# A change to a kernel

A Trainium2 kernel in Tile. Each change is traced through the code before it is run; then its result is given, and at the end why.

## The kernel

This version passes the check below. Parts that the changes do not touch are left out, as marked.

~~~python
import math
from contextlib import ExitStack
from types import SimpleNamespace
import numpy as np
import concourse.bass as bass
import concourse.tile as tile
from concourse import bass_isa, mybir
from concourse._compat import with_exitstack
from concourse.masks import make_identity
F32 = mybir.dt.float32
BF16 = mybir.dt.bfloat16
F32R = mybir.dt.float32r
I32 = mybir.dt.int32
U8 = mybir.dt.uint8
AF = mybir.ActivationFunctionType
ALU = mybir.AluOpType
AX = mybir.AxisListType
PSUM = bass.MemoryType.PSUM
P = 128
B, S, SK, D = 8, 256, 512, 128
H, DH = 16, 8
NT = B * S // P
NEG = -1.0e30
VW = DH + 1
# ... lines 25 to 41 left out
def _rope_tables():
    ar = np.arange(0, DH, 2, dtype=np.float32)
    theta = (np.float32(1.0) / (np.power(np.float32(10000.0), ar) / np.float32(DH))).astype(np.float32)
    at = (np.arange(B, dtype=np.float32)[:, None] * theta[None, :]).astype(np.float32)
    cos, sin = np.cos(at), np.sin(at)
    one = np.concatenate([cos, cos, -sin, sin], -1).astype(np.float32)
# ... lines 48 to 53 left out
def _weights(a):
# ... lines 55 to 101 left out
    fill = lambda m: np.concatenate([m.reshape(32, -1), np.zeros((96, m.size // 32), np.float32)], 0)
# ... lines 103 to 122 left out
def _pack(inputs):
    w = _weights(inputs)
    arrays, at = {}, {}
    for layer, mats in w.items():
# ... lines 127 to 139 left out
def _norm(E, b, engine=None):
    nc = E.nc
    st = E.ln.tile([P, 2, 6], F32, name="ln_st")
    mv = E.ln.tile([P, 2, 2], F32, name="ln_mv")
    for q in range(2):
        nc.vector.bn_stats(st[:, q, :], E.x[:, 2 * b + q, :])
        nc.vector.bn_aggr(mv[:, q, :], st[:, q, :])
    rstd = E.ln.tile([P, 2], F32, name="ln_rstd")
    nc.gpsimd.tensor_scalar(rstd, mv[:, :, 1], EPS, None, ALU.add)
    nc.gpsimd.tensor_tensor(rstd, rstd, E.neg_half[:, :2], ALU.pow)
    z = E.ln.tile([P, 2, D], F32, name="ln_z")
    for q in range(2):
        (engine or nc.vector).tensor_scalar(
            z[:, q, :], E.x[:, 2 * b + q, :], mv[:, q, 0:1], rstd[:, q : q + 1], ALU.subtract, ALU.mult
        )
    return z
def _normed(E, b, z, psum, turn_over=None):
    ps = psum.tile([P, 2, D], F32, tag="g", name="ln_ps")
    for q in range(2):
        if turn_over:
            turn_over(ps[:, q, :], z[:, q, :])
        else:
            E.nc.tensor.transpose(ps[:, q, :], z[:, q, :], E.ident)
    E.nc.scalar.copy(E.xt(b), ps.rearrange("p q t -> p (q t)"))
def _layer_norm(E, b, psum):
    _normed(E, b, _norm(E, b), psum)
def _pipeline(n, first, second, lag=1):
    for i in range(n + lag):
        if i < n:
            first(i)
        if i >= lag:
# ... lines 171 to 270 stand in the diff
            self.v.append(one.tile([P, SK // P, H * VW + 32 - VW], F32, name=f"mh_v{i}"))
            self.k.append(one.tile([P, H // 2, SK], F32R, name=f"mh_k{i}"))
            self.q.append(one.tile([P, H, S], F32R, name=f"mh_q{i}"))
        self.made = 0
    def fills(self):
        fill = self.E.nc.gpsimd.memset
        for q, k, v in zip(self.q, self.k, self.v):
            yield lambda k=k: fill(k[64:, :, :].bitcast(F32), 0.0)
# ... lines 279 to 285 stand in the diff
    def begin(self, layer, keys, bias=True):
        E, nc, W = self.E, self.E.nc, self.E.w(layer)
        self.layer, self.keys, self.bias = layer, keys, bias
        self.n = keys(0).shape[1]
        self.ready = {}
        if bias:
            ps = self.g.tile([P, D], F32, tag="g", name="mh_bps")
            bvt = self.one.tile([P, D], F32, tag="bvt", name="mh_bvt")
            nc.gpsimd.tensor_copy(bvt, W("bv").to_broadcast([P, D]))
            nc.tensor.matmul(ps, bvt, W("wo"), start=True, stop=True)
            self.row = self.one.tile([P, D], F32, tag="row", name="mh_row")
            nc.vector.tensor_tensor(self.row, ps, W("bo"), ALU.add)
    def steps(self, b):
        E, nc, W, n = self.E, self.E.nc, self.E.w(self.layer), self.n
        i, at = self.made % 2, n * (self.made // 2 % (SK // n))
        q, k = self.q.pop(0), self.k[i][:, :, at : at + n]
        self.q.append(q)
        v = self.v[i][:, at // P : (at + n) // P, :]
        self.made += 1
        got = {}
        def project(what, src, m):
            ps = self.g.tile([P, m], F32, tag="g", name=f"mh_{what}ps")
            self.mm(ps, W("w" + what), src, start=True, stop=True)
            full = self.one.tile([P, m], F32, tag=f"{what}f", name=f"mh_{what}f")
            nc.scalar.activation(full, ps, AF.Identity, bias=W("b" + what))
            parts = self.one.tile([P, 2, m], F32R, tag=f"{what}p", name=f"mh_{what}p")
            nc.gpsimd.tensor_copy(parts[:, 0, :], full)
            nc.gpsimd.tensor_tensor(parts[:, 1, :], full, parts[:, 0, :], ALU.subtract)
            got[what] = parts.bitcast(F32)
        def spread_k(j):
            to = k[:64, :, :].bitcast(F32).rearrange("(a j) s n -> j a s n", j=4)
            nc.sync.dma_start(to[j], got["k"][:, (0, 1, 0, 1)[j], :])
        def spread_q(r, j):
            to = q[32 * r : 32 * r + 32, r::2, :].bitcast(F32).rearrange("(d j) s n -> j d s n", j=4)
            nc.sync.dma_start(to[j], got["q"][64 * r : 64 * r + 64, (0, 0, 1, 1)[j], :])
        def values():
            ps = self.g.tile([P, n // P, D], F32, tag="g", name="mh_vps")
            for c in range(n // P):
                self.mm(ps[:, c, :], self.keys(b)[:, c * P : c * P + P], W("wv"), start=True, stop=True)
            to = v[:, :, : H * VW].rearrange("p k (h d) -> p k h d", d=VW)
            nc.scalar.copy(to[:, :, :, :DH], ps.rearrange("p k (h d) -> p k h d", d=DH))
        def rest():
            if self.bias:
                E.pre_add(b, self.row)
            self.ready[b] = SimpleNamespace(q=q, k=k, v=v)
        two = lambda f, g: lambda: (f(), g())
        spread = [lambda j=j: spread_k(j) for j in range(4)]
        spread += [lambda r=r, j=j: spread_q(r, j) for j in range(4) for r in range(2)]
        early = [lambda: project("k", self.keys(b), n), lambda: project("q", E.xt(b), S), rest]
        return early, [two(*spread[i : i + 2]) for i in range(0, 12, 2)], values
    def mm(self, *a, **kw):
        return self.E.tc.keep_in_program_order(self.E.nc.tensor.matmul(*a, **kw))
    def turn_over(self, out, in_):
        return self.E.tc.keep_in_program_order(self.E.nc.tensor.transpose(out, in_, self.E.ident))
    def first(self):
# ... lines 341 to 359 stand in the diff
    now = [0]
    def later(steps, f):
        todo.setdefault(now[0] + steps, []).append(f)
    units, extras = {}, {}
    def maxima(t):
        b, h = divmod(t, H)
        if h == 0 and key_bias:
            extras[b] = key_bias(b)
        if h % 4 == 0:
            u = units[t // 4] = SimpleNamespace(r=ready[b], es={}, extra=extras.get(b))
            u.nm = sm.tile([P, 2, 4], F32, name="mh_nm")
        u = units[t // 4]
        q, k = u.r.q[:TOP, h, :], u.r.k[:TOP, h // 2, :]
        def lowest(at, scores, lowered):
            rest = wk.tile([P, S if causal else n], BF16, name="mh_rest")
            nc.vector.tensor_tensor_reduce(
                rest[:, : scores.shape[1]], scores, lowered, -1.0, -FLOOR, ALU.add, ALU.min, accum_out=at
            )
        col = slice(h % 4, h % 4 + 1)
        if causal:
            ps = ps_a.tile([P, 3 * P], F32, tag="a", name="mh_sps")
            mm(ps[:, :P], q[:, :P], k[:, :P], start=True, stop=True, skip_group_check=True)
            mm(ps[:, P:], q[:, P:], k, start=True, stop=True, skip_group_check=True)
            by = (u.extra or E.causal)[0].rearrange("p i k -> p (i k)")
# ... lines 384 to 386 left out
        for c in range(2):
            ps = ps_a.tile([P, n], F32, tag="a", name="mh_sps")
            mm(ps, q[:, c * P : c * P + P], k, start=True, stop=True, skip_group_check=True)
            if mask is not None:
                lowest(u.nm[:, c, col], ps, mask[0][:, c, :])
            else:
                nc.vector.tensor_reduce(u.nm[:, c, col], ps, AX.X, ALU.max, negate=True)
    def turn(i):
        u = units[i]
        nm = u.nm
        hi = sm.tile([P, 2, 4], F32R, name="mh_hi")
        nc.gpsimd.tensor_copy(hi, nm)
        u.nx = sm.tile([P, 2, 2, 4], F32, name="mh_nx")
        nc.gpsimd.tensor_copy(u.nx[:, :, 0, :], hi)
        nc.gpsimd.tensor_tensor(u.nx[:, :, 1, :], nm, hi, ALU.subtract)
    def turned(i):
        u = units[i]
# ... lines 404 to 458 stand in the diff
            mm(ps[:, c, :], E.xt(b)[:, c * P : c * P + P], W("wg"), start=True, stop=True)
        gates[b] = gp.tile([P, 2, D], F32, name="mh_gates")
        nc.vector.tensor_tensor(gates[b], ps, W("bg").unsqueeze(1).to_broadcast([P, 2, D]), ALU.add)
        nc.scalar.activation(gates[b], gates[b], AF.Sigmoid)
    def combine(i):
        u = units.pop(i)
        b, u4 = divmod(i, 4)
        ops = ps_a.tile([P, S], F32, tag="a", name="mh_ops")
        for kt in range(nk):
            for r in range(4):
                moving = u.es[r, kt]
                at = (4 * u4 + r) * VW
                mm(
                    ops[32 * r : 32 * r + 32, S - moving.shape[1] :], u.r.v[:, kt, at : at + 32], moving,
                    start=kt == 0, stop=kt == nk - 1,
                )
        if u4 % 2 == 0:
            osbs[b] = wk.tile([P, 2, S], F32, name="mh_osb")
        nc.scalar.copy(osbs[b][:, u4 % 2, :], ops)
        if u4 % 2:
            later(slow, lambda: divide(b, u4 // 2))
    def divide(b, s2):
        if s2 == 0:
            outs[b] = wk.tile([P, 2, 4, 4, DH], F32, name="mh_o")
        osb = osbs.pop(b)
        ps = pg.tile([P, 2, 2, 4, 32], F32, tag="g", name="mh_otps")
# ... lines 485 to 493 left out
        for q in range(2):
            nc.vector.tensor_tensor(
                outs[b][:, q, 2 * s2 : 2 * s2 + 2, :, :], ps[:, q, :, :, :DH],
                rs[:, q, :, :].unsqueeze(3).to_broadcast([P, 2, 4, DH]), ALU.mult,
            )
        if s2:
            if gate:
                o = outs[b].rearrange("p q s r d -> p q (s r d)")
                nc.gpsimd.tensor_tensor(o, o, gates.pop(b), ALU.mult)
            later(2 * slow, lambda: finish(b))
    def finish(b):
        o = outs.pop(b).rearrange("p q s r d -> p q (s r d)")
        ps = pg.tile([P, 2, P], F32, tag="g", name="mh_ctps")
        for q in range(2):
            turn_over(ps[:, q, :], o[:, q, :])
        ot = wk.tile([P, 2, P], F32, name="mh_ot")
        nc.scalar.copy(ot, ps)
        later(slow, lambda: project_out(b, ot))
    def project_out(b, ot):
        ps = pg.tile([P, 2, D], F32, tag="g", name="mh_yps")
        for q in range(2):
            mm(ps[:, q, :], ot[:, q, :], W("wo"), start=True, stop=True)
        E.add(b, ps)
        z = _norm(E, b, nc.gpsimd)
# ... lines 518 to 523 stand in the diff
        now[0] = t
        b, h = divmod(t, H)
# ... lines 526 to 543 stand in the diff
            exps(t - lag)
        c = t - lag - 4
        if c % 4 == 0 and 0 <= c < H * B:
            combine(c // 4)
        for f in todo.pop(t, ()):
            f()
# ... lines 550 to 583 stand in the diff
        rt = rp.tile([P, B * 2], I32, name="km_rt")
        nc.sync.dma_start(rt, E.ins["key_mask_t"])
        nc.gpsimd.tensor_scalar(kt.rearrange("p b i -> p (b i)"), rt, 0.0, NEG, ALU.is_equal, ALU.mult)
    cq = pool.tile([P, 3, P], F32, name="km_cq")
    ck = pool.tile([P, 3, P], F32, name="km_ck")
    for c, pattern, cm in ((cq, -1, 1), (ck, 1, -1)):
        nc.gpsimd.memset(c, 0.0)
        for i in (0, 2):
            nc.gpsimd.affine_select(
                out=c[:, i, :], in_=c[:, i, :], compare_op=ALU.is_ge, fill=NEG, base=0,
                pattern=[[pattern, P]], channel_multiplier=cm,
            )
    def key_bias(b):
        mq = mk.tile([P, 3, P], BF16, name="km_q")
        nc.gpsimd.tensor_tensor(mq[:, 0:2, :], cq[:, 0:2, :], kb[:, b, 0:1, :].to_broadcast([P, 2, P]), ALU.add)
        nc.gpsimd.tensor_tensor(mq[:, 2, :], cq[:, 2, :], kb[:, b, 1, :], ALU.add)
        mt = mk.tile([P, 3, P], BF16, name="km_k")
        nc.gpsimd.tensor_scalar(mt[:, 0:2, :], ck[:, 0:2, :], kt[:, b, 0:1], None, ALU.add)
        nc.gpsimd.tensor_scalar(mt[:, 2, :], ck[:, 2, :], kt[:, b, 1:2], None, ALU.add)
        return mq, mt
    return key_bias
def _l3_xattn(E, ctx):
    _heads_attention(E, ctx, causal=True, key_bias=E.key_bias, gate=True)
def _top2(E, pool, v, n, before):
    nc = E.nc
    shape = [P, NT, n, n]
# ... lines 610 to 612 left out
    flat = eq.rearrange("p t a b -> p t (a b)")
# ... lines 614 to 621 left out
def _l0_ffn(E, ctx, pg):
    nc, W = E.nc, E.w("L0_ffn")
    wk = ctx.enter_context(E.tc.tile_pool(name="moe", bufs=2, side="right"))
# ... lines 625 to 627 left out
    with E.tc.tile_pool(name="moe1", bufs=1, side="right") as one:
        ps = pg.tile([P, NT, NE], F32, tag="g", name="moe_rps")
# ... lines 630 to 651 left out
    def up(g, e):
        xt = E.xt2(g)
# ... lines 654 to 665 left out
        ps = pg.tile([P, 4, D], F32, tag="g", name="moe_dps")
# ... lines 667 to 680 left out
    def unit(g):
        acts = {}
        def first(e):
# ... lines 684 to 686 left out
def _l1_attn(E, ctx, pg):
    nc, W = E.nc, E.w("L1_attn")
    one = ctx.enter_context(E.tc.tile_pool(name="ra1", bufs=1, side="right"))
    wk = ctx.enter_context(E.tc.tile_pool(name="ra", bufs=2, side="right"))
    pp = ctx.enter_context(E.tc.tile_pool(name="rap", bufs=3, side="right"))
    scale = DH ** -0.5
# ... lines 693 to 695 left out
    def row(i):
# ... lines 697 to 703 left out
        raw = qk[:, :, i, :].rearrange("p q (h d) -> p q h d", d=DH)
# ... lines 705 to 724 left out
        nc.scalar.activation(sc, sc, AF.Exp, scale=scale)
# ... lines 726 to 745 left out
def _l1_xattn(E, ctx, pg):
    nc, W = E.nc, E.w("L1_xattn")
    wk = ctx.enter_context(E.tc.tile_pool(name="xa", bufs=2, side="right"))
    pe = ctx.enter_context(E.tc.tile_pool(name="xae", bufs=4, side="right"))
    scale = D ** -0.5
    st = {}
    def weigh(b):
        ps = pg.tile([P, S], F32, tag="g", name="xa_qps")
        nc.tensor.matmul(ps, W("wq"), E.xt(b), start=True, stop=True)
        qt = wk.tile([P, S], F32, name="xa_q")
        nc.scalar.activation(qt, ps, AF.Identity, bias=W("bq"))
        ps = pg.tile([P, SK], F32, tag="g", name="xa_kps")
        nc.tensor.matmul(ps, W("wk"), E.keys(b), start=True, stop=True)
        kt = wk.tile([P, SK], F32, name="xa_k")
        nc.scalar.activation(kt, ps, AF.Identity, bias=W("bk"))
        es = []
        for q in range(2):
# ... lines 763 to 768 left out
            sm = pe.tile([P, 1], F32, name="xa_sm")
# ... lines 770 to 772 left out
        ps = pg.tile([P, 4, D], F32, tag="g", name="xa_vps")
# ... lines 774 to 777 left out
        st[b] = es, v
    def apply(b):
        es, v = st.pop(b)
        for q, (e, sm) in enumerate(es):
# ... lines 782 to 793 left out
def _l1_ffn(E, ctx, pg):
    nc, W = E.nc, E.w("L1_ffn")
    one = ctx.enter_context(E.tc.tile_pool(name="rk1", bufs=1, side="right"))
    wk = ctx.enter_context(E.tc.tile_pool(name="rk", bufs=2, side="right"))
# ... lines 798 to 808 left out
    def channels(g):
        mr, mk = mixed.pop((g, 0)), mixed.pop((g, 1))
        ps = pg.tile([P, 512], F32, tag="g", name="rk_kps")
        nc.tensor.matmul(ps, W("wk"), mk, start=True, stop=True)
# ... lines 813 to 815 left out
        ps = pg.tile([P, 4, D], F32, tag="g", name="rk_rps")
# ... lines 817 to 820 left out
        ps = pg.tile([P, 4, D], F32, tag="g", name="rk_ops")
# ... lines 822 to 831 left out
def _l2_attn(E, ctx, pg):
    nc, W = E.nc, E.w("L2_attn")
    wk = ctx.enter_context(E.tc.tile_pool(name="fa", bufs=2))
    scale = DH ** -0.5
    NO = len(OFFS)
    heads = lambda a: a.rearrange("p (h d) -> p h d", d=DH)
    st = {}
    def weigh(t):
        b, half = divmod(t, 2)
        at = slice(half * P, half * P + P)
# ... lines 842 to 845 left out
        ps = pg.tile([P, D], F32, tag="g", name="fa_qps")
# ... lines 847 to 874 left out
        nc.scalar.activation(a, a, AF.Exp, scale=scale)
# ... lines 876 to 880 left out
        st[t] = v[:, :no, :]
# ... lines 882 to 885 left out
        ps = pg.tile([P, P], F32, tag="g", name="fa_tps")
# ... lines 887 to 889 left out
        ps = pg.tile([P, D], F32, tag="g", name="fa_yps")
        nc.tensor.matmul(ps, ot, W("wo"), start=True, stop=True)
# ... lines 892 to 894 left out
    return lambda g: _pipeline(4, lambda i: weigh(4 * g + i), lambda i: apply(4 * g + i))
def _middle(E, names):
    with ExitStack() as last, ExitStack() as scope, ExitStack() as early:
        banks = lambda to, name, bufs, side="left": to.enter_context(
            E.tc.tile_pool(name=name, bufs=bufs, space=PSUM, side=side)
        )
        E.mid_ln = banks(last, "mid_ln", 1)
        mid = banks(scope, "mid_pg", 4, "right")
        moe = banks(early, "moe_pg", 3) if "L0_ffn" in names else None
        units = {}
        for n in names:
            if n != "L2_attn":
                units[n] = MIDDLE[n](E, scope, moe if n == "L0_ffn" else mid)
        for s in range(len(names) + 3):
            for k in reversed(range(len(names))):
                if not 0 <= s - k < 4:
                    continue
                if names[k] == "L2_attn":
                    if s == k:
                        early.close()
                        units["L2_attn"] = _l2_attn(E, last, banks(last, "fa_pg", 3))
                    if s == k + 3:
                        scope.close()
                        E.draining()
                units[names[k]](s - k)
def _l2_ffn(E, ctx):
# ... lines 921 to 927 stand in the diff
        n, w = to.shape[0], to.shape[1]
        u = t[:n, :w]
        engine.tensor_scalar(u, of, inv, 127.0, ALU.mult, ALU.min)
        engine.tensor_scalar(u, u, -128.0, ROUND, ALU.max, ALU.add)
        engine.tensor_scalar(to, u, -ROUND, None, ALU.add)
    def inverse(name, s, n=P):
        inv = one.tile([P, s.shape[1]], F32, name=name)
        nc.vector.reciprocal(inv[:n, :], s[:n, :])
        return inv
    def transposed(to, of):
        n, w = of.shape
        ps = pg.tile([P, P], F32, tag="g", name="qf_tps")
        nc.tensor.transpose(ps[:w, :n], of, E.ident[:n, :n])
        nc.vector.tensor_copy(to, ps[:w, :n])
    wq, ws = {}, {}
    for name in ("gate", "up"):
        s = one.tile([P, 3], F32, name=f"qf_s_{name}")
        wt = one.tile([P, 3, P], BF16, name=f"qf_w_{name}")
        for c, n in IC:
            src = W(name)[:n, c * P : c * P + P]
            nc.vector.tensor_reduce(s[:n, c : c + 1], src, AX.X, ALU.max, apply_absolute_value=True)
# ... lines 949 to 965 left out
    ps = pg.tile([P, P], F32, tag="g", name="qf_srow")
    nc.tensor.matmul(ps, E.ones, diag, start=True, stop=True)
# ... lines 968 to 987 left out
        for to, s in ((sg, ws["gate"]), (su, ws["up"])):
# ... lines 989 to 992 left out
    for g in range(4):
# ... lines 994 to 996 left out
        for c, n in IC:
            pgate = pg.tile([P, 512], F32, tag="g", name="qf_gps")
            nc.tensor.matmul(pgate[:n, :], wq["gate"][:, c, :n], xq, start=True, stop=True)
# ... lines 1000 to 1002 left out
            nc.scalar.activation(si[:n, :], pgate[:n, :], AF.Silu, scale=sg[:n, c : c + 1])
            o = h[:n, c, g, :]
            nc.vector.scalar_tensor_tensor(o, pup[:n, :], su[:n, c : c + 1], si[:n, :], ALU.mult, ALU.mult)
            nc.vector.tensor_reduce(hm[:n, 3 * g + c : 3 * g + c + 1], o, AX.X, ALU.max, apply_absolute_value=True)
# ... lines 1007 to 1009 left out
    for g in range(4):
# ... lines 1011 to 1013 left out
        ps = pg.tile([P, 4, D], F32, tag="g", name="qf_dps")
# ... lines 1015 to 1020 left out
        nc.vector.tensor_tensor(y, ps, srow.unsqueeze(1).to_broadcast([P, 4, D]), ALU.mult)
        for b in range(2):
            E.add(2 * g + b, y[:, 2 * b : 2 * b + 2, :])
            _layer_norm(E, 2 * g + b, pg)
        if g == 0:
            E.draining()
def _l3_ffn(E, ctx):
    nc, W = E.nc, E.w("L3_ffn")
# ... lines 1029 to 1035 stand in the diff
        nc.vector.tensor_scalar(w, W("qw")[:, i * D : i * D + D].bitcast(I32), 1.0 / 7.5, -1.0, ALU.mult, ALU.add)
        w3 = w.rearrange("p (g e) -> p g e", e=16)
        sc = W("scales")[:, i * 8 : i * 8 + 8].unsqueeze(2).to_broadcast([P, 8, 16])
        nc.vector.tensor_tensor(w3, w3, sc, ALU.mult)
        ps = pg.tile([P, D], F32, tag="g", name="lf_wps")
        nc.tensor.matmul(ps, w, E.ident, start=True, stop=False)
        nc.tensor.matmul(
            ps, W("la")[:32, i * D : i * D + D], W("lb")[:32, i * D : i * D + D], start=False, stop=True
        )
        nc.scalar.copy(weff[:, i, :], ps)
    flat = lambda v: v.rearrange("p b t -> p (b t)")
    two = lambda v: v.rearrange("p (b t) -> p b t", b=2)
    h = [E.xt2(g) for g in range(4)]
    def narrow(blk, g):
        ps = pg.tile([P, 4, D], F32, tag="g", name="lf_yps")
# ... lines 1051 to 1055 left out
        nc.vector.tensor_tensor(z, ps, row.unsqueeze(1).to_broadcast([P, 4, D]), ALU.add)
        st = wk.tile([P, 4, 6], F32, name="lf_st")
        mv = wk.tile([P, 4, 2], F32, name="lf_mv")
        for t in range(4):
            nc.vector.bn_stats(st[:, t, :], z[:, t, :])
            nc.vector.bn_aggr(mv[:, t, :], st[:, t, :])
# ... lines 1062 to 1069 left out
    def widen(blk, g):
        ps = pg.tile([P, 512], F32, tag="g", name="lf_zps")
# ... lines 1072 to 1074 left out
        nc.scalar.activation(
            a, ps, AF.Gelu, bias=W("beta")[:, blk : blk + 1], scale=W("gamma")[:, blk : blk + 1]
        )
        ps = pg.tile([P, 512], F32, tag="g", name="lf_ops")
        nc.tensor.matmul(ps, weff[:, 2 * blk + 1, :], a, start=True, stop=True)
        new = hp.tile([P, 2, S], F32, name="lf_h")
# ... lines 1081 to 1083 left out
    def leave(g):
        ps = pg.tile([P, 4, D], F32, tag="g", name="lf_tps")
        for t in range(4):
            nc.tensor.transpose(ps[:, t, :], flat(h[g])[:, t * P : t * P + P], E.ident)
# ... lines 1088 to 1095 left out
            leave(g)
    _pipeline(12, lambda i: narrow(*divmod(i, 4)), second, lag=2)
HEADS = {
    "L0_xattn": lambda E: E.heads.begin("L0_xattn", E.keys),
    "L2_xattn": lambda E: E.heads.begin("L2_xattn", E.keys),
    "L3_attn": lambda E: E.heads.begin("L3_attn", E.xt),
# ... lines 1102 to 1108 stand in the diff
    "L0_ffn": _l0_ffn, "L1_attn": _l1_attn, "L1_xattn": _l1_xattn, "L1_ffn": _l1_ffn, "L2_attn": _l2_attn,
}
@with_exitstack
def kernel_body(ctx: ExitStack, tc: tile.TileContext, ins, at, out, layers=ALL):
    nc = tc.nc
    const = ctx.enter_context(tc.tile_pool(name="const", bufs=1))
    E = SimpleNamespace(nc=nc, tc=tc, ins=ins)
    E.ln = ctx.enter_context(tc.tile_pool(name="ln", bufs=3))
    E.x = const.tile([P, NT, D], F32, name="x")
# ... lines 1118 to 1140 stand in the diff
    E.keys = lambda b: ctx_t[:, b * SK : (b + 1) * SK]
    E.ident = const.tile([P, P], F32, name="ident")
    make_identity(nc, E.ident)
    E.ident16 = const.tile([P, P], BF16, name="ident16")
    nc.vector.tensor_copy(E.ident16, E.ident)
    E.ones = const.tile([P, P], F32, name="ones")
    nc.gpsimd.memset(E.ones, 1.0)
    E.neg_half = const.tile([P, 4], F32, name="neg_half")
    nc.gpsimd.memset(E.neg_half, -0.5)
    causal = const.tile([P, 3, P], BF16, name="causal")
    nc.gpsimd.memset(causal[:, 1, :], 0.0)
    with tc.tile_pool(name="tri", bufs=1) as pool:
        tri = pool.tile([P, P], F32, name="tri")
        nc.gpsimd.memset(tri, 0.0)
        nc.gpsimd.affine_select(
            out=tri, in_=tri, compare_op=ALU.is_ge, fill=NEG, base=0, pattern=[[-1, P]], channel_multiplier=1
        )
        for i in (0, 2):
            nc.gpsimd.tensor_copy(causal[:, i, :], tri)
    E.causal, E.later = (causal,), causal[:, 0, :]
    xts = []
    for g in range(4):
        t = const.tile([P, 2, P + S], F32, name=f"xt{g}")
        nc.gpsimd.memset(t[:, :, :P], 0.0)
        xts.append(t)
    E.xt = lambda b, back=0: xts[b // 2][:, b % 2, P - back : P - back + S]
    E.xt2 = lambda g, back=0: xts[g][:, :, P - back : P - back + S]
    def add(b, y):
        v = E.x[:, 2 * b : 2 * b + 2, :]
        nc.vector.tensor_tensor(v, y, v, ALU.add)
    def pre_add(b, row):
        v = E.x[:, 2 * b : 2 * b + 2, :]
        nc.gpsimd.tensor_tensor(v, v, row.unsqueeze(1).to_broadcast([P, 2, D]), ALU.add)
    oview = out.rearrange("(t p) d -> p t d", p=P)
    def store(b):
        nc.sync.dma_start(oview[:, 2 * b : 2 * b + 2, :], E.x[:, 2 * b : 2 * b + 2, :])
    E.add, E.pre_add, E.store = add, pre_add, store
# ... lines 1178 to 1184 stand in the diff
        E.unfilled = list(E.heads.fills()) if fill else []
    def begin(layer):
        if layer in HEADS and layer not in begun:
            begun.add(layer)
            if not E.heads:
                heads()
            fills, E.unfilled = E.unfilled, []
            for f in fills[:3]:
                f()
            HEADS[layer](E)
# ... lines 1195 to 1226 stand in the diff
            E.key_bias = _l3_masks(E, late)
        with ExitStack() as scope:
# ... lines 1229 to 1234 stand in the diff
def kernel(**inputs):
    import concourse.bacc as bacc
    from concourse.bass_utils import run_bass_kernel_spmd
    arrays, at = _pack(inputs)
    nc = bacc.Bacc("TRN2", target_bir_lowering=False, num_devices=1)
    ins = {
        name: nc.dram_tensor("in_" + name, a.shape, mybir.dt.from_np(a.dtype), kind="ExternalInput").ap()
        for name, a in arrays.items()
    }
    out = nc.dram_tensor("out_x", (B * S, D), F32, kind="ExternalOutput").ap()
    with tile.TileContext(nc) as tc:
        kernel_body(tc, ins, at, out)
    r = run_bass_kernel_spmd(nc, [{"in_" + n: a for n, a in arrays.items()}], core_ids=[0])
    return np.asarray(r.results[0]["out_x"]).reshape(B, S, D)
~~~

## The check

Each version is built for the chip and then run in the instruction-level simulator with its race detector on. The run must end, and the outputs must be finite and agree with the reference within bounds. A version can fail by a data race, a semaphore race, a deadlock, NaN or inf, wrong values, a read of memory that it has not written, or a refusal by the build. The simulator fills memory that was never written with NaN and refuses most reads of bytes that still belong to an earlier tile. Tile gives a tile its slot at its first write; tiles of one tag take their slots in the order in which the code first writes them, while other ready work may be reordered; a deadlock over slots is found when the kernel is built. The race detector takes semaphore waits and drains, with what follows from them, as order. Queue order serves between TensorE's matmuls and transposes, except in the row-tile case below; on another engine it does not order a compute instruction's write after an earlier compute instruction's read, whatever the distance. It also counts as data races, when nothing orders them, two engines on one PSUM bank and 32-partition quadrant, reads included; two matmuls from different row tiles of one tiling mode into one bank and quadrant; and two Pool instructions in which different Q7 cores both read or both write the same 16 partitions, the cores being counted from each operand's start partition. A wait on an engine's compute instruction covers its earlier compute instructions. Most reads of SBUF or PSUM bytes last written under another tensor's name are refused, padding included.

## Change 1, to the kernel above

~~~diff
--- before.py
+++ after.py
@@ -171,100 +171,110 @@
             second(i - lag)
 def _l0_attn(E, ctx):
     nc, W = E.nc, E.w("L0_attn")
-    wk = ctx.enter_context(E.tc.tile_pool(name="la", bufs=2))
-    one = ctx.enter_context(E.tc.tile_pool(name="la1", bufs=1))
-    pw = ctx.enter_context(E.tc.tile_pool(name="la_pw", bufs=2, space=PSUM))
-    pg = ctx.enter_context(E.tc.tile_pool(name="la_pg", bufs=3, space=PSUM))
+    one = ctx.enter_context(E.tc.tile_pool(name="la", bufs=1))
+    wk = ctx.enter_context(E.tc.tile_pool(name="la2", bufs=2))
+    pg, mm, turn_over = E.heads.g, E.heads.mm, E.heads.turn_over
     scale = 64 ** -0.5
     cts = []
     for i in range(2):
-        ct = one.tile([P, 8, P], F32, name=f"la_ct{i}")
+        ct = one.tile([P, 4, P], F32, name=f"la_ct{i}")
         nc.gpsimd.memset(ct, 0.0)
         cts.append(ct)
-    st = {}
     fills = E.heads.fills()
-    def softmaxes(b):
-        next(fills, lambda: None)()
+    bank = lambda shape, name: pg.tile(shape, F32, tag="g", name=name)
+    for b in range(B):
+        fill = lambda: next(fills, lambda: None)()
         E.pre_add(b, W("bo"))
-        qs = wk.tile([P, 2, 16, 64], F32, name="la_q")
+        qs = one.tile([P, 2, 16, 64], F32, name="la_q")
         for q in range(2):
-            ps = pw.tile([P, 16, 64], F32, tag="w", name="la_qps")
-            flat = ps.rearrange("p h d -> p (h d)")
+            e = qs[:, q, :, :]
+            mx = wk.tile([P, 16], F32, name="la_mx")
             for n in range(2):
-                nc.tensor.matmul(
-                    flat[:, n * 512 : n * 512 + 512], E.xt(b)[:, q * P : q * P + P],
+                hs = slice(8 * n, 8 * n + 8)
+                ps = bank([P, 8, 64], "la_qps")
+                mm(
+                    ps.rearrange("p h d -> p (h d)"), E.xt(b)[:, q * P : q * P + P],
                     W("wq")[:, n * 512 : n * 512 + 512], start=True, stop=True,
                 )
-            mx = wk.tile([P, 16], F32, name="la_mx")
-            nc.vector.tensor_reduce(mx, ps, AX.X, ALU.max)
-            e = qs[:, q, :, :]
-            nc.vector.tensor_tensor(e, ps, mx.unsqueeze(2).to_broadcast([P, 16, 64]), ALU.subtract)
+                nc.vector.tensor_reduce(mx[:, hs], ps, AX.X, ALU.max)
+                nc.vector.tensor_tensor(
+                    e[:, hs, :], ps, mx[:, hs].unsqueeze(2).to_broadcast([P, 8, 64]), ALU.subtract
+                )
+                yield
             nc.scalar.activation(e, e, AF.Exp, scale=scale)
             sm = wk.tile([P, 16], F32, name="la_sm")
             nc.vector.tensor_reduce(sm, e, AX.X, ALU.add)
             nc.vector.reciprocal(sm, sm)
             nc.gpsimd.tensor_tensor(e, e, sm.unsqueeze(2).to_broadcast([P, 16, 64]), ALU.mult)
-        ek = wk.tile([P, 8, S], F32, name="la_ek")
+            fill()
+        ek = one.tile([P, 8, S], F32, name="la_ek")
         sums = wk.tile([P, 8], F32, name="la_sums")
         nmx = wk.tile([P, 8], F32, name="la_nmx")
         for c2 in range(4):
-            ps = pg.tile([P, 2, S], F32, tag="g", name="la_kps")
+            ps = bank([P, 2, S], "la_kps")
             for j in range(2):
                 c = 2 * c2 + j
-                nc.tensor.matmul(ps[:, j, :], W("wk")[:, c * P : c * P + P], E.xt(b), start=True, stop=True)
+                mm(ps[:, j, :], W("wk")[:, c * P : c * P + P], E.xt(b), start=True, stop=True)
             nc.vector.tensor_reduce(nmx[:, 2 * c2 : 2 * c2 + 2], ps, AX.X, ALU.max, negate=True)
             for j in range(2):
                 c = 2 * c2 + j
                 nc.scalar.activation(
                     ek[:, c, :], ps[:, j, :], AF.Exp, bias=nmx[:, c : c + 1], accum_out=sums[:, c : c + 1]
                 )
+            yield
         nc.vector.reciprocal(sums, sums)
-        st[b] = qs, ek, sums
-    def combine(b):
-        qs, ek, sums = st.pop(b)
-        ks = one.tile([P, 2, 8, P], F32, name="la_k")
-        for q in range(2):
-            for h in range(2):
-                ps = pg.tile([P, 4, P], F32, tag="g", name="la_tps")
+        fill()
+        kss = []
+        for h in range(2):
+            ks = wk.tile([P, 2, 4, P], F32, tag="k", name="la_k")
+            kss.append(ks)
+            for q in range(2):
+                ps = bank([P, 4, P], "la_tps")
                 for c in range(4):
-                    nc.tensor.transpose(ps[:, c, :], ek[:, 4 * h + c, q * P : q * P + P], E.ident)
-                if h:
-                    nc.scalar.copy(ks[:, q, 4 * h : 4 * h + 4, :], ps)
-                else:
-                    nc.vector.tensor_copy(ks[:, q, 4 * h : 4 * h + 4, :], ps)
-        ct = cts[b % 2]
+                    turn_over(ps[:, c, :], ek[:, 4 * h + c, q * P : q * P + P])
+                (nc.vector.tensor_copy, nc.scalar.copy)[q](ks[:, q, :, :], ps)
+                yield
         qf = qs.rearrange("p q (c h) d -> p q c (h d)", h=2)
-        ps = pw.tile([P, 8, P], F32, tag="w", name="la_cps")
+        for h in range(2):
+            ps = bank([P, 4, P], "la_cps")
+            for c in range(4):
+                for q in range(2):
+                    mm(ps[:, c, :], kss[h][:, q, c, :], qf[:, q, 4 * h + c, :], start=q == 0, stop=q == 1)
+            for r in (slice(0, 64), slice(64, 128)):
+                nc.vector.tensor_tensor(
+                    cts[h][r, :, r], ps[r, :, r],
+                    sums[r, 4 * h : 4 * h + 4].unsqueeze(2).to_broadcast([64, 4, 64]), ALU.mult,
+                )
+            yield
+        gs = []
+        for h in range(2):
+            ps = bank([P, 4, P], "la_gps")
+            for c in range(4):
+                o = (4 * h + c) * P
+                mm(ps[:, c, :], cts[h][:, c, :], W("wo")[:, o : o + P], start=True, stop=True)
+            gs.append(wk.tile([P, 4, P], F32, tag="k", name="la_g"))
+            nc.scalar.copy(gs[h], ps)
+            yield
+        ps = bank([P, P], "la_mps")
         for c in range(8):
-            for q in range(2):
-                nc.tensor.matmul(ps[:, c, :], ks[:, q, c, :], qf[:, q, c, :], start=q == 0, stop=q == 1)
-        for r in (slice(0, 64), slice(64, 128)):
-            nc.vector.tensor_tensor(
-                ct[r, :, r], ps[r, :, r], sums[r, :].unsqueeze(2).to_broadcast([64, 8, 64]), ALU.mult
-            )
-        ps = pw.tile([P, 8, P], F32, tag="w", name="la_gps")
-        for c in range(8):
-            nc.tensor.matmul(ps[:, c, :], ct[:, c, :], W("wo")[:, c * P : c * P + P], start=True, stop=True)
-        gs = one.tile([P, 8, P], F32, name="la_g")
-        nc.scalar.copy(gs, ps)
-        ps = pg.tile([P, P], F32, tag="g", name="la_mps")
-        for c in range(8):
-            nc.tensor.matmul(ps, W("wvt")[:, c * P : c * P + P], gs[:, c, :], start=c == 0, stop=c == 7)
+            mm(ps, W("wvt")[:, c * P : c * P + P], gs[c // 4][:, c % 4, :], start=c == 0, stop=c == 7)
         m = wk.tile([P, P], F32, name="la_m")
         nc.vector.tensor_copy(m, ps)
-        ps = pg.tile([P, 2, P], F32, tag="g", name="la_yps")
+        yield
+        ps = bank([P, 2, P], "la_yps")
         for q in range(2):
-            nc.tensor.matmul(ps[:, q, :], E.xt(b)[:, q * P : q * P + P], m, start=True, stop=True)
+            mm(ps[:, q, :], E.xt(b)[:, q * P : q * P + P], m, start=True, stop=True)
         E.add(b, ps)
-        _layer_norm(E, b, pg)
-        if b == 5:
-            E.draining()
-    _pipeline(B, softmaxes, combine)
+        z = _norm(E, b)
+        yield
+        yield
+        _normed(E, b, z, pg, turn_over)
+        yield b
 class _Heads:
     def __init__(self, E, ctx):
         self.E, nc = E, E.nc
         one = ctx.enter_context(E.tc.tile_pool(name="hd", bufs=1, side="right"))
-        self.g = ctx.enter_context(E.tc.tile_pool(name="hd_g", bufs=1, space=PSUM, side="right"))
+        self.g = ctx.enter_context(E.tc.tile_pool(name="hd_g", bufs=2, space=PSUM, side="right"))
         self.one = one
         self.q, self.k, self.v = [], [], []
         for i in range(2):
@@ -279,7 +289,7 @@
             yield lambda k=k: fill(k[TOP : TOP + 2, :, :].bitcast(F32), 1.0)
             yield lambda q=q, v=v: (fill(q.bitcast(F32), 0.0), fill(v, 1.0))
     def third(self, ctx):
-        pool = ctx.enter_context(self.E.tc.tile_pool(name="hd3", bufs=1))
+        pool = ctx.enter_context(self.E.tc.tile_pool(name="hd3", bufs=1, side="right"))
         q = pool.tile([P, H, S], F32R, name="mh_q2")
         self.E.nc.gpsimd.memset(q.bitcast(F32), 0.0)
         self.q.insert(0, q)
@@ -341,19 +351,20 @@
         early, spread, values = self.steps(0)
         for f in early + spread + [values]:
             f()
-def _heads_attention(E, ctx, causal=False, mask=None, key_bias=None, gate=False):
+def _heads_attention(E, ctx, causal=False, mask=None, key_bias=None, gate=False, guest=None):
     hd, nc, W = E.heads, E.nc, E.w(E.heads.layer)
     n, ready = hd.n, hd.ready
     nk = n // P
     scale = DH ** -0.5
     lag = 12 if causal else 8
     slow = 2 if causal else 1
-    wk = ctx.enter_context(E.tc.tile_pool(name="mh", bufs=2))
-    sm = ctx.enter_context(E.tc.tile_pool(name="mhs", bufs=4))
-    pe = ctx.enter_context(E.tc.tile_pool(name="mhe", bufs=4 if causal else 6))
+    pool = lambda name, bufs: ctx.enter_context(E.tc.tile_pool(name=name, bufs=bufs, side="right"))
+    wk = pool("mh", 2)
+    sm = pool("mhs", 4)
+    pe = pool("mhe", 8 if causal else 10)
     pg = hd.g
     ps_a = ctx.enter_context(E.tc.tile_pool(name="mh_pa", bufs=3, space=PSUM))
-    ps_b = ctx.enter_context(E.tc.tile_pool(name="mh_pb", bufs=2, space=PSUM))
+    ps_b = ctx.enter_context(E.tc.tile_pool(name="mh_pb", bufs=3, space=PSUM))
     mm = hd.mm
     turn_over = hd.turn_over
     todo = {}
@@ -404,55 +415,45 @@
         ps = pg.tile([P, 2, P], F32, tag="g", name="mh_mps")
         for c in range(2):
             turn_over(ps[:8, c, :], u.nx[:, c, :, :].rearrange("p a h -> p (a h)"))
-        m = sm.tile([8, S], F32R, name="mh_m")
+        m = wk.tile([8, S], F32R, name="mh_m")
         nc.scalar.copy(m, ps[:8].rearrange("p c q -> p (c q)"))
         h0 = 4 * (i % 4)
         nc.scalar.dma_start(u.r.q[TOP : TOP + 2, h0 : h0 + 4, :].bitcast(F32), m.bitcast(F32))
     def exps(t):
         u, h = units[t // 4], t % H
         if causal:
-            if h % 2:
-                return
-            ps = ps_b.tile([P, 2, 512], F32, tag="b", name="mh_bsps")
+            ps = ps_b.tile([P, 384], F32, tag="b", name="mh_bsps")
+            if u.extra:
+                mm(ps, E.ident16, u.extra[1], start=True, stop=False, skip_group_check=True)
+            else:
+                mm(
+                    ps.rearrange("p (i q) -> p i q", q=P)[:, 0:3:2, :], E.later,
+                    E.ident16.unsqueeze(1).to_broadcast([P, 2, P]), start=True, stop=False, skip_group_check=True,
+                )
+            for kt in range(2):
+                mm(
+                    ps[:, 256 * kt : 256 + P * kt], u.r.k[:, h // 2, kt * P : kt * P + P],
+                    u.r.q[:, h, kt * P :], start=False, stop=kt == 1, skip_group_check=True,
+                )
+            e = pe.tile([P, 384], F32, tag="e", name="mh_e")
+            nc.scalar.activation(e, ps, AF.Exp, scale=scale)
+            u.es[h % 4, 0], u.es[h % 4, 1] = e[:, :S], e[:, S:]
+            return
+        for kt in range(0, nk, 2):
+            ps = ps_b.tile([P, 2, S], F32, tag="b", name="mh_bsps")
+            if mask is not None:
+                mm(ps, E.ident16, mask[1][:, kt : kt + 2, :], start=True, stop=False, skip_group_check=True)
             for j in range(2):
-                if u.extra:
-                    mm(ps[:, j, :384], E.ident16, u.extra[1], start=True, stop=False, skip_group_check=True)
-                else:
-                    mm(
-                        ps[:, j, :].rearrange("p (i q) -> p i q", q=P)[:, 0:3:2, :], E.later,
-                        E.ident16.unsqueeze(1).to_broadcast([P, 2, P]), start=True, stop=False,
-                        skip_group_check=True,
-                    )
-            for kt in range(2):
-                for j in range(2):
-                    mm(
-                        ps[:, j, 256 * kt : 256 + P * kt], u.r.k[:, h // 2, kt * P : kt * P + P],
-                        u.r.q[:, h + j, kt * P :], start=False, stop=kt == 1, skip_group_check=True,
-                    )
-            e = pe.tile([P, 2, 384], F32, tag="e", name="mh_e")
-            nc.scalar.activation(e, ps[:, :, :384], AF.Exp, scale=scale)
-            for j in range(2):
-                u.es[h % 4 + j, 0], u.es[h % 4 + j, 1] = e[:, j, :S], e[:, j, S:]
-            return
-        ps = ps_b.tile([P, nk, S], F32, tag="b", name="mh_bsps")
-        if mask is not None:
-            for kt in range(0, nk, 2):
                 mm(
-                    ps[:, kt : kt + 2, :], E.ident16, mask[1][:, kt : kt + 2, :], start=True, stop=False,
-                    skip_group_check=True,
+                    ps[:, j, :], u.r.k[:, h // 2, (kt + j) * P : (kt + j + 1) * P], u.r.q[:, h, :],
+                    start=mask is None, stop=True, skip_group_check=True,
                 )
-        for kt in range(nk):
-            mm(
-                ps[:, kt, :], u.r.k[:, h // 2, kt * P : kt * P + P], u.r.q[:, h, :], start=mask is None, stop=True,
-                skip_group_check=True,
-            )
-        e = pe.tile([P, nk, S], F32, tag="e", name="mh_e")
-        nc.scalar.activation(e, ps, AF.Exp, scale=scale)
-        for kt in range(nk):
-            u.es[h % 4, kt] = e[:, kt, :]
+            e = pe.tile([P, 2, S], F32, tag="e", name="mh_e")
+            nc.scalar.activation(e, ps, AF.Exp, scale=scale)
+            u.es[h % 4, kt], u.es[h % 4, kt + 1] = e[:, 0, :], e[:, 1, :]
     outs, osbs, gates = {}, {}, {}
     if gate:
-        gp = ctx.enter_context(E.tc.tile_pool(name="mhg", bufs=2))
+        gp = pool("mhg", 2)
     def gate_of(b):
         ps = pg.tile([P, 2, D], F32, tag="g", name="mh_gps")
         for c in range(2):
@@ -518,6 +519,13 @@
         later(3 * slow, lambda: normed(b, z))
     def normed(b, z):
         _normed(E, b, z, pg, turn_over)
+    normed_already = set(range(B)) if guest is None else {0}
+    credit = [0.0]
+    def visit(rate):
+        credit[0] += rate
+        while credit[0] >= 1:
+            credit[0] -= 1
+            normed_already.add(next(guest, None))
     free = lag + 4
     t, end = 0, H * B + lag + 4
     while t < end or todo:
@@ -526,18 +534,25 @@
         if b + 1 < B:
             if h == 0:
                 early, spread, values = hd.steps(b + 1)
-            if 2 <= h < 5:
-                early[h - 2]()
-            if 0 <= h - (5 if causal else 8) < 6:
-                spread[h - (5 if causal else 8)]()
-            if h == 13:
-                values()
+            if causal:
+                at = {2: early[:1], 3: early[1:2], 4: early[2:], 13: [values]}
+                at.update({5 + i: spread[i : i + 1] for i in range(6)})
+            else:
+                at = {6: early[:1], 8: spread[:1], 9: spread[1:2] + early[1:], 13: spread[5:] + [values]}
+                at.update({10 + i: spread[2 + i : 3 + i] for i in range(3)})
+            if not causal and h == 9:
+                while b + 1 not in normed_already:
+                    visit(1)
+            for f in at.get(h, ()):
+                f()
         if gate and b < B and h == 6:
             gate_of(b)
         if t < H * B:
             maxima(t)
             if t % 4 == 3:
                 turn(t // 4)
+        if guest:
+            visit(2.4 if t < 9 else 1.4)
         if t % 4 == 1 and 4 < t < H * B + 2:
             turned(t // 4 - 1)
         if 0 <= t - lag < H * B:
@@ -550,34 +565,52 @@
         if t == H * (B - 2) + 12 + free:
             E.draining()
         t += 1
-def _l0_xattn(E, ctx):
+def _l0(E, names, given_up):
     nc = E.nc
-    pool = ctx.enter_context(E.tc.tile_pool(name="msk", bufs=1))
-    m = pool.tile([P, 2, SK], BF16, name="mask_b")
-    mt = pool.tile([P, 4, S], BF16, name="mask_t")
-    with E.tc.tile_pool(name="msk_raw", bufs=1) as rp, E.tc.tile_pool(name="msk_ps", bufs=2, space=PSUM) as pp:
-        raw = rp.tile([P, 2, SK], U8, name="mask_raw")
-        nc.sync.dma_start(raw, E.ins["mask"].rearrange("(q p) k -> p q k", p=P))
-        f = rp.tile([P, 2, SK], F32, name="mask_f")
-        nc.vector.tensor_scalar(f, raw, 0.0, NEG, ALU.is_equal, ALU.mult)
-        nc.vector.tensor_copy(m, f)
-        for q in range(2):
-            ps = pp.tile([P, 4, P], F32, tag="m", name="mask_ps")
-            for k in range(4):
-                nc.tensor.transpose(ps[:, k, :], f[:, q, k * P : k * P + P], E.ident)
-            nc.scalar.copy(mt[:, :, q * P : q * P + P], ps)
-    _heads_attention(E, ctx, mask=(m, mt))
+    with ExitStack() as scope, ExitStack() as first:
+        if "L0_xattn" in names:
+            pool = scope.enter_context(E.tc.tile_pool(name="msk", bufs=1, side="right"))
+            m = pool.tile([P, 2, SK], BF16, name="mask_b")
+            mt = pool.tile([P, 4, S], BF16, name="mask_t")
+            with E.tc.tile_pool(name="msk_raw", bufs=1) as rp, E.tc.tile_pool(
+                name="msk_ps", bufs=2, space=PSUM
+            ) as pp:
+                raw = rp.tile([P, 2, SK], U8, name="mask_raw")
+                nc.scalar.dma_start(raw, E.ins["mask"].rearrange("(q p) k -> p q k", p=P))
+                f = rp.tile([P, 2, SK], F32, name="mask_f")
+                nc.gpsimd.tensor_scalar(f, raw, 0.0, NEG, ALU.is_equal, ALU.mult)
+                nc.gpsimd.tensor_copy(m, f)
+                for q in range(2):
+                    ps = pp.tile([P, 4, P], F32, tag="m", name="mask_ps")
+                    for k in range(4):
+                        nc.tensor.transpose(ps[:, k, :], f[:, q, k * P : k * P + P], E.ident)
+                    nc.scalar.copy(mt[:, :, q * P : q * P + P], ps)
+        steps = None
+        if "L0_attn" in names:
+            def steps():
+                yield from _l0_attn(E, first)
+                first.close()
+                given_up()
+            steps = steps()
+            if "L0_xattn" not in names:
+                for _ in steps:
+                    pass
+                return
+            while next(steps) != 0:
+                pass
+        E.begin("L0_xattn")
+        _heads_attention(E, scope, mask=(m, mt), guest=steps)
 def _l2_xattn(E, ctx):
     _heads_attention(E, ctx)
 def _l3_attn(E, ctx):
     _heads_attention(E, ctx, causal=True)
 def _l3_masks(E, ctx):
     nc = E.nc
-    pool = ctx.enter_context(E.tc.tile_pool(name="km", bufs=1))
-    mk = ctx.enter_context(E.tc.tile_pool(name="kmb", bufs=2))
+    pool = ctx.enter_context(E.tc.tile_pool(name="km", bufs=1, side="right"))
+    mk = ctx.enter_context(E.tc.tile_pool(name="kmb", bufs=2, side="right"))
     kb = pool.tile([P, B, 2, P], BF16, name="km")
     kt = pool.tile([P, B, 2], F32, name="km_t")
-    with E.tc.tile_pool(name="km_raw", bufs=1) as rp:
+    with E.tc.tile_pool(name="km_raw", bufs=1, side="right") as rp:
         raw = rp.tile([P, B * S], I32, name="km_raw")
         nc.sync.dma_start(raw, E.ins["key_mask"].to_broadcast([P, B * S]))
         nc.gpsimd.tensor_scalar(kb.rearrange("p b i k -> p (b i k)"), raw, 0.0, NEG, ALU.is_equal, ALU.mult)
@@ -921,7 +954,7 @@
     nc, W = E.nc, E.w("L2_ffn")
     one = ctx.enter_context(E.tc.tile_pool(name="qf1", bufs=1))
     wk = ctx.enter_context(E.tc.tile_pool(name="qf", bufs=2))
-    pg = ctx.enter_context(E.tc.tile_pool(name="qf_pg", bufs=7, space=PSUM))
+    pg = ctx.enter_context(E.tc.tile_pool(name="qf_pg", bufs=6, space=PSUM))
     IC = ((0, P), (1, P), (2, 96))
     def quantise(to, of, inv, engine=nc.vector):
         t = wk.tile([P, 512], F32, name="qf_t")
@@ -1029,7 +1062,7 @@
     one = ctx.enter_context(E.tc.tile_pool(name="lf1", bufs=1))
     wk = ctx.enter_context(E.tc.tile_pool(name="lf", bufs=4))
     hp = ctx.enter_context(E.tc.tile_pool(name="lfh", bufs=8))
-    pg = ctx.enter_context(E.tc.tile_pool(name="lf_pg", bufs=7, space=PSUM))
+    pg = ctx.enter_context(E.tc.tile_pool(name="lf_pg", bufs=6, space=PSUM))
     weff = one.tile([P, 6, D], F32, name="lf_w")
     for i in range(6):
         w = wk.tile([P, D], F32, name="lf_dq")
@@ -1102,7 +1135,7 @@
     "L3_xattn": lambda E: E.heads.begin("L3_xattn", lambda b: E.keys(b)[:, :S], bias=False),
 }
 LAYERS = {
-    "L0_attn": _l0_attn, "L0_xattn": _l0_xattn, "L2_xattn": _l2_xattn, "L2_ffn": _l2_ffn,
+    "L2_xattn": _l2_xattn, "L2_ffn": _l2_ffn,
     "L3_attn": _l3_attn, "L3_xattn": _l3_xattn, "L3_ffn": _l3_ffn,
 }
 MIDDLE = {
@@ -1118,23 +1151,23 @@
     xin = ins["x"].rearrange("(t p) d -> p t d", p=P)
     for b in range(B):
         (nc.sync, nc.scalar)[b % 2].dma_start(E.x[:, 2 * b : 2 * b + 2, :], xin[:, 2 * b : 2 * b + 2, :])
-    big = ctx.enter_context(tc.tile_pool(name="big", bufs=1))
-    small = ctx.enter_context(tc.tile_pool(name="small", bufs=2))
     blocks = {}
-    def load(layer, pool=None):
+    def load(layer, pool, **tag):
         src = ins["w_" + layer]
         n = src.shape[1]
-        if pool:
-            t = pool.tile([P, n], F32, name="w_" + layer)
-        else:
-            t = (big if n > 2048 else small).tile([P, n], F32, tag="w", name="w_" + layer)
+        t = pool.tile([P, n], F32, name="w_" + layer, **tag)
         nc.sync.dma_start(t[:, : n // 2], src[:, : n // 2])
         nc.sync.dma_start(t[:, n // 2 :], src[:, n // 2 :])
         blocks[layer] = t
     def w(layer):
         return lambda name: blocks[layer][:, at[layer, name][0] : sum(at[layer, name])]
     E.w = w
-    load(layers[0])
+    hd = ctx.enter_context(ExitStack())
+    first_w = ExitStack()
+    if "L0_xattn" in layers[:2]:
+        load("L0_xattn", hd.enter_context(tc.tile_pool(name="w_x", bufs=1, side="right")))
+    if layers[0] == "L0_attn":
+        load("L0_attn", first_w.enter_context(tc.tile_pool(name="w_0", bufs=1)))
     ctx_t = const.tile([P, B * SK], F32, name="ctx_t")
     for b in range(0, B, 2):
         nc.scalar.dma_start(ctx_t[:, b * SK : (b + 2) * SK], ins["ctx_t"][:, b * SK : (b + 2) * SK])
@@ -1178,7 +1211,6 @@
     with tc.tile_pool(name="first_ps", bufs=4, space=PSUM) as first:
         for b in range(B):
             _layer_norm(E, b, first)
-    hd = ctx.enter_context(ExitStack())
     begun = set()
     def heads(fill=True):
         E.heads = _Heads(E, hd)
@@ -1195,32 +1227,49 @@
             E.heads.first()
             for f in fills[3:]:
                 f()
-    E.heads = None
+    E.heads, E.begin = None, begin
     if layers[0] == "L0_attn":
         heads(fill=False)
-    late = ctx.enter_context(ExitStack())
+    late, big, small = ctx.enter_context(ExitStack()), ctx.enter_context(ExitStack()), []
     parts, i = [], 0
+    kind = lambda layer: "L0" if layer in ("L0_attn", "L0_xattn") else "middle" if layer in MIDDLE else layer
     while i < len(layers):
         n = 1
-        while layers[i] in MIDDLE and i + n < len(layers) and layers[i + n] in MIDDLE:
+        while i + n < len(layers) and kind(layers[i + n]) == kind(layers[i]):
             n += 1
         parts.append(layers[i : i + n])
         i += n
+    def prefetch(layer):
+        if not small:
+            small.append(ctx.enter_context(tc.tile_pool(name="small", bufs=2)))
+        if layer in ("L0_ffn", "L3_ffn"):
+            load(layer, big.enter_context(tc.tile_pool(name="big", bufs=1)))
+        elif layer:
+            load(layer, small[0], tag="w")
+    if kind(layers[0]) != "L0":
+        prefetch(layers[0])
     for i, part in enumerate(parts):
         layer, following = part[0], parts[i + 1][0] if i + 1 < len(parts) else None
         E.draining = lambda: begin(following)
-        if layer in MIDDLE:
+        if kind(layer) == "L0":
+            def given_up():
+                first_w.close()
+                prefetch(following)
+            _l0(E, part, given_up)
+            if layer != "L0_attn":
+                given_up()
+            continue
+        if kind(layer) == "middle":
             hd.close()
             E.heads = None
             with tc.tile_pool(name="mid_w", bufs=1) as pool:
                 for n in part[1:]:
                     load(n, pool)
-                if following:
-                    load(following)
+                prefetch(following)
                 _middle(E, part)
+            big.close()
             continue
-        if following:
-            load(following)
+        prefetch(following)
         begin(layer)
         if layer == "L3_attn" or (layer == "L3_xattn" and i == 0):
             E.heads.third(late)
@@ -1229,6 +1278,7 @@
             LAYERS[layer](E, scope)
         if layer == "L3_xattn":
             late.close()
+    big.close()
     if layers[-1] != "L3_ffn":
         for b in range(B):
             store(b)
~~~

### Trace

1. Hunks in order.
 - `_l0_attn` becomes a generator. It uses `E.heads.g` (tag `g`), `la` with bufs=1 and `la2` with bufs=2; `la_k` and `la_g` share tag `k`, and `cts` is indexed by head half.
 - `hd_g` goes from 1 to 2 banks; `hd3` moves to the right side.
 - `_heads_attention` gains `guest`; its SBUF pools move right; `mhe` becomes 10 or 8, `mh_pb` 3; `mh_m` moves to `wk`.
 - `exps` writes one bank per tile.
 - The schedule dict `at` and `visit` are new.
 - `_l0` replaces `_l0_xattn`; the mask work moves to Pool.
 - The `km*` pools move right; `qf_pg` and `lf_pg` drop to 6.
 - Weight loading uses `w_x`, `w_0`, `big`, `small` and `given_up`.

2. PSUM banks. In L0 attention with its guest: `hd_g` 2 + `mh_pa` 3 + `mh_pb` 3 = 8. An `mh_bsps` tile is [P,2,256] fp32 = 2048 B or [P,384] = 1536 B, one bank each. Mask setup: 2 + 2. `qf_pg` and `lf_pg`: 6 + 2 = 8. Middle before its drain: 1 + 4 + 3 = 8 with `hd` closed; after `scope.close()`: 1 + 3 + 2. The count fits everywhere.

3. SBUF while guest and heads coexist, in bytes.
 - Left: const 8192+16384+512+256+512+32+768+12288 = 38944; `ln` 3×1152 = 3456; `w_0` about 4224 columns = 16896; `la` 4096+8192+8192 = 20480; `la2` 2×2752 = 5504. Sum 85280.
 - Right: `w_x` about 2592; `hd` 5376+32768+32768+1024+9216 = 81152; `msk` 4096; `mh` 2×6208 = 12416; `mhs` 512; `mhe` 20480. Sum 121248.
 - Total 206528 against about 208 KiB, so about 6.5 KB spare. `divide` has left-out lines that may hold a small extra tile.
 - After `given_up`, the attention pools hold 33408 where they held 10368+4608+24576 = 39552, a saving above `w_x`; the `big` and `small` weights existed before.

4. Stack order of pools. `first.close()` frees `la` and `la2`; is anything above them on the left? All attention SBUF pools are `side="right"`, and `msk_raw` closed before the generator's first `next`. Then `first_w.close()` frees `w_0`, whose left neighbours above (`tri`, `msk_raw`, `la*`) are gone. `small` then `big` open on the left, so `big.close()` after the middle finds `big` on top, `mid_w` having closed. `hd.close()` comes after `scope` has released `msk` and `mh*`.

5. Generator counts. Yields per batch: 4 (`la_qps`) + 4 (`la_kps`) + 4 (`la_tps`) + 2 + 2 + 1 + 2 + 1 = 20. `while next(steps) != 0` stops at `yield b` with 0, since None differs from 0. The guest then has 7×20 steps and one exhausting call. By t=8 the credit is 21.6, 21 visits, so batch 1 is out at the 20th; at t=9 `while b + 1 not in normed_already` passes, and that loop would advance the guest otherwise. By t=105, for batch 7, over 140 visits have been made. The end at t=140 leaves far more than 141, so `given_up()` runs; `if layer != "L0_attn"` prevents a second call.

6. Are the head buffers filled before use? `fills()` yields 3 per buffer pair, six in all; `fill()` runs twice in the q loop and once after `ek`, 3 per batch. Batch 0 fills k0, q0, v0 before `E.begin("L0_xattn")`, where `first()` writes and reads only those. Batch 1 fills k1, q1, v1. `spread[:1]` at t=8 writes `k[:64]`, while the fill writes `k[64:]` and `k[TOP:TOP+2]`; q spreads start at h=10 and `values` at h=13, after the loop at h=9. `maxima` for batch 1 begins at t=16. All bytes are written first.

7. Schedule overlaps. Spread pairs: 0 and 1 carry k, 2 to 5 carry q. `early[:1]` (project k) at 6 precedes pair 0 at 8; project q at 9 precedes pair 2 at 10; 11, 12 and 13 take pairs 3, 4, 5. k for b+1 reuses b−1's buffer: b−1's last `exps` is at 16b+7, before the h=8 spread. v: the last `combine` of b−1 is at 16b+8, before 13. `rest` adds the row to x after guest batch b+1 has normed it, so no sum is taken early. The causal table reproduces the old times.

8. Could slots deadlock? It is enough if each accessor comes before the tile that reuses the slot.
 - `mhe`: unit 0 writes 8 tiles, the next head's `exps` writes 2 more at t−lag=4, then `combine(0)` frees 8: exactly 10. Causal: 4+1 of 8.
 - Tag `k`: ks0, ks1, g0, g1. g0 takes ks0's slot after `la_cps` has read it; the next batch's ks0 waits for `la_mps`, earlier in code.
 - Tag `g`: every guest bank is read before its `yield`, heads' likewise in one call.
 - `ln` bufs=3: guest z lives two yields, heads' z three steps at slow=1; at most two live.
 - `la_q` and `la_ek` with bufs=1: last readers (`la_cps`, `la_tps`) precede the next batch's writers.
 The `keep_in_program_order` chain follows the same code order, so no cycle arises.

9. Values in PSUM. `la_cps` closes each c group (q=0 start, q=1 stop) before the next start in the bank; the Trainium skill says a start clears bits and not data, so finished groups stand. In causal `exps` without `u.extra` the mask start covers columns 0–127 and 256–383 and clears the bank's bits; k·q then adds there and overwrites 128–255. In the masked case one 512-column start is followed by adds. `e[:, :S]` and `e[:, S:]` have widths 256 and 128, as `combine` expects. Halving `mx` by `hs` keeps each head's own maximum.

10. Operand legality. Pool now reads `raw` (U8, SBUF) and writes fp32 then BF16, no PSUM; `rt` int32 on Pool has the same form. The `cts` write uses partitions 64–127 on all three operands. `cts[h]` off-diagonals stay zero from the memset, since only `[r, :, r]` is written; its reuse each batch is a tracked write after read.

11. Weight slots. `small` rotates L2_xattn, L2_ffn, L3_attn, L3_xattn over 2 slots; each third load waits on a layer whose accesses are already in code. L3_ffn enters a new `big`.

12. No fault was found. The riskiest new access is head buffer 1, filled by the guest while the host advances; it is closed by `while b + 1 not in normed_already`. Tight margins are the ten `mhe` slots, met exactly, and the SBUF sum. The forecast is a pass.

Verdict before the run: it passes the check (chance of passing: 80 in 100).

### Result

The version passed the check. It also gave the right result on a Trainium2 chip.

## Why change 1 passed

A near version read memory that it had not written, or went out of bounds:

~~~text
RuntimeError: Attempt to read data for sbuf tensor mh_q0_259 (id: 54) accessed memory that's partially uninitialized
~~~

From that version to this one:

~~~diff
--- before.py
+++ after.py
@@ -184,7 +184,5 @@
     bank = lambda shape, name: pg.tile(shape, F32, tag="g", name=name)
     for b in range(B):
-        for f in (next(fills, None), next(fills, None)) if b < 2 else (next(fills, None),):
-            if f:
-                f()
+        fill = lambda: next(fills, lambda: None)()
         E.pre_add(b, W("bo"))
         qs = one.tile([P, 2, 16, 64], F32, name="la_q")
@@ -209,4 +207,5 @@
             nc.vector.reciprocal(sm, sm)
             nc.gpsimd.tensor_tensor(e, e, sm.unsqueeze(2).to_broadcast([P, 16, 64]), ALU.mult)
+            fill()
         ek = one.tile([P, 8, S], F32, name="la_ek")
         sums = wk.tile([P, 8], F32, name="la_sums")
@@ -225,4 +224,5 @@
             yield
         nc.vector.reciprocal(sums, sums)
+        fill()
         kss = []
         for h in range(2):
~~~

The change could most easily have broken at the first read of the head buffers, which need zeros and ones around the spread data. `fills()` yields three fills per set of q, k and v buffers: `k[64:, :, :]`, `k[TOP : TOP + 2, :, :]`, then the one with `fill(q.bitcast(F32), 0.0)`. `_l0` runs the generator only until batch 0 yields 0, then calls `E.begin("L0_xattn")`. `heads(fill=False)` leaves `E.unfilled` empty, so nothing there fills the rest.

In the passing version `fill()` stands inside the q loop (two trips), and once after `nc.vector.reciprocal(sums, sums)`. Batch 0 therefore issues three fills, the third covering `mh_q0` and its v buffer. Batch 1 issues the other three by its ninth visit, at t=3.

The near version ran two fills per batch for `b < 2`, so `mh_q0` was unfilled at `begin`. `spread_q` writes only part of it, and the guest's next fill comes after `maxima(0)`, which reads `u.r.q[:TOP, h, :]`. The message names `mh_q0` as partially uninitialized; that `maxima` is the failing reader is likely, since no reader is named. The deciding rule is the check's refusal of unwritten bytes, with the counts taken from the code.

The trace in hindsight. The forecast was right. Step 6 decided it by counting "3 per batch" and placing batch 0's fills before `E.begin("L0_xattn")`.

Step 3 is false at "`la2` 2×2752": tag `k` is sized by `la_k`, [P,2,4,P] fp32 = 4096 bytes, so `la2` is 2×4800 = 9600. The left sum becomes 89376 and the total 210624, leaving about 2,200 bytes, not "about 6.5 KB". That sum also rested on a guessed 4224 columns, a guessed `w_x` width and left-out lines in `divide`; the build settles that the space suffices.

Step 12 named head buffer 1 as riskiest; the near version broke on buffer 0, which `while b + 1 not in normed_already` does not guard. The pass also settles the `mhe` slot count.

To carry over. When one-time buffer fills are handed out by a generator that another phase overtakes, count the fills issued before the first consumer against the number each buffer needs, the last one included.
